# A change to a kernel

A Trainium2 kernel in raw Bass. Each change is traced through the code before it is run; then its result is given, and at the end why.

## The inputs

From the reference program:

~~~python
kernel_name = 'mk_gnn_preln_d4_gnn_r32_d20f0c'
~~~

The reference program's inputs, by name, type and shape:

~~~text
x: float32 [3125, 64]
src: int32 [53125]
dst: int32 [53125]
edge_attr_16: float32 [53125, 16]
edge_attr_64: float32 [53125, 64]
edge_attr_9: float32 [53125, 9]
edge_type_8: int32 [53125]
L0_gnn_W1: float32 [136, 64]
L0_gnn_b1: float32 [64]
L0_gnn_W2: float32 [64, 64]
L0_gnn_b2: float32 [64]
L1_gnn_W: float32 [64, 256]
L1_gnn_W_edge: float32 [16, 256]
L1_gnn_att_src: float32 [4, 64]
L1_gnn_att_dst: float32 [4, 64]
L1_gnn_att_edge: float32 [4, 64]
L1_gnn_bias: float32 [256]
L1_gnn_Wp: float32 [256, 64]
L1_gnn_bp: float32 [64]
L1_gnn_gamma: float32 [64]
L1_gnn_beta: float32 [64]
L2_gnn_W: float32 [64, 64]
L2_gnn_b: float32 [64]
L3_gnn_Wq: float32 [64, 128]
L3_gnn_Cqk: float32 [64, 9, 128]
L3_gnn_Cv: float32 [64, 9, 128]
L3_gnn_k_w1: float32 [64, 64]
L3_gnn_k_b1: float32 [64]
L3_gnn_k_w2: float32 [64, 128]
L3_gnn_k_b2: float32 [128]
L3_gnn_v_w1: float32 [64, 64]
L3_gnn_v_b1: float32 [64]
L3_gnn_v_w2: float32 [64, 128]
L3_gnn_v_b2: float32 [128]
L3_gnn_W_out: float32 [128, 64]
L3_gnn_W_self: float32 [64, 64]
L3_gnn_gamma: float32 [64]
L3_gnn_beta: float32 [64]
~~~

## The kernel

This version passes the check below. Parts that the changes do not touch are left out, as marked.

~~~python
from contextlib import ExitStack
import concourse.bass as bass
from concourse import mybir
F32 = mybir.dt.float32
BF16 = mybir.dt.bfloat16
I32 = mybir.dt.int32
ALU = mybir.AluOpType
ACT = mybir.ActivationFunctionType
AX = mybir.AxisListType
N = 3125
D = 64
E = 53125
PN = 125
NJ = N // PN
W = 128
# ... lines 16 to 21 left out
NW = N + W
# ... lines 23 to 31 left out
        self.eng, self.sem, self.n = eng, sem, 0
# ... lines 33 to 35 left out
    def link(self, ins):
        self.mark(ins)
        self.eng.wait_ge(self.sem, self.n)
class LoopChain:
    def __init__(self, eng, sem, i, steps, done=0):
        self.eng, self.sem, self.at, self.k, self.steps = eng, sem, i * steps, done, steps
    def link(self, ins):
        self.mark(ins)
        self.eng.wait_ge(self.sem, self.at + self.k)
# ... lines 45 to 49 left out
def rounds(n, k):
    return [(a, min(k, n - a)) for a in range(0, n, k)]
def build(nc, A, out):
    with ExitStack() as ctx:
# ... lines 54 to 57 left out
        def tmp(name, shape, dt=F32):
            return layer.enter_context(nc.sbuf_tensor(name, shape, dt))
        def sem(name):
            sems.append(nc.alloc_semaphore(name=name))
            return sems[-1]
# ... lines 63 to 70 left out
        bank = [psum[:, b * 512:(b + 1) * 512] for b in range(8)]
        X = sb("X", [PN, NJ, D])
        H = sb("H", [PN, NJ, D])
        HT_all = sb("HT", [128, N])
        HT = HT_all[0:D, :]
        acc = sb("acc", [128, 3, NW])
# ... lines 77 to 97 left out
        TA = dram("TA", [N, D])
        TB = dram("TB", [NW, D])
        DL = dram("DL", [1, EP], BF16)
        l_x, l_i, l_w0 = sem("l_x"), sem("l_i"), sem("l_w0")
# ... lines 102 to 104 left out
        dr_i = tmp("dr_i", [NT // GT, GT, W], I32)
        dr_f = tmp("dr_f", [NT // GT, GT, W])
        dr_b = tmp("dr_b", [NT // GT, GT, W], BF16)
# ... lines 108 to 114 stand in the diff
                sp.dma_start(base_i[:], A["dst"][0:1, :].partition_broadcast(128)).then_inc(l_i, 16)
                w1d = A["L0_gnn_W1"]
                sp.dma_start(w1[:], w1d[0:2 * D, :].rearrange("(a k) n -> k a n", a=2)).then_inc(l_w0, 16)
# ... lines 118 to 125 left out
                sp.dma_start(TB[N:NW, :], zero[:, 0:D]).then_inc(l_zero, 16)
# ... lines 127 to 131 left out
                sp.wait_ge(l_x, 16)
# ... lines 133 to 147 left out
            def _(dve):
                c = Chain(dve, c_dve)
                c.mark(dve.memset(acc[:], 0.0))
# ... lines 151 to 160 left out
                c.link(dve.tensor_tensor(wedge[:], wedge[:], atte[:], ALU.mult))
                c.mark(dve.tensor_reduce(v16[:], wedge[:], AX.X, ALU.add))
                dve.wait_ge(l_d, 16)
# ... lines 164 to 169 stand in the diff
            c.link(dve.tensor_reduce(st[:, 0, :], src[:], AX.X, ALU.add))
            c.link(dve.tensor_scalar(st[:, 1, :], st[:, 0, :], -1.0 / D, None, ALU.mult))
            c.link(dve.tensor_tensor(XC[:], src[:], bc(1), ALU.add))
            c.link(dve.tensor_tensor(dst[:], XC[:], XC[:], ALU.mult))
            c.link(dve.tensor_reduce(st[:, 2, :], dst[:], AX.X, ALU.add))
# ... lines 175 to 183 left out
        def transpose_steps(pe, s_t, s_free, src=H):
            for r, (j0, n) in enumerate(rounds(NJ, 4)):
# ... lines 186 to 190 left out
        def transposed_copy_steps(act, s_t, s_free, dst=HT):
            for r, (j0, n) in enumerate(rounds(NJ, 4)):
                act.wait_ge(s_t, r + 1)
                act.activation(dst[0:D, j0 * PN:(j0 + n) * PN], bank[r % 2][0:D, 0:n * PN], ACT.Copy).then_inc(s_free, 1)
# ... lines 195 to 220 left out
        def bases_of(eng, i, k):
            _, values = nc.values_load_multi_w_load_instructions(
                base_i[0:1, bass.ds(i * UT + k * GT, GT)], engines=[eng.engine], min_val=0, max_val=N - 1,
# ... lines 224 to 233 left out
        def place_load(dl, eng, i, k, s_dl, s_oT, s_step):
            wait(eng, s_oT, i * UG + (k - DR + 1))
            eng.sem_inc(s_step, 1)
            cols = bass.ds((i * UG + k) * GT * W, GT * W)
            eng.dma_start(dl[:, k % DR, :], DL[:, cols].partition_broadcast(128)).then_inc(s_dl[k % DR], 16)
# ... lines 239 to 241 left out
        def one_hot_ring_step(one, dve, i, k, s_one):
            dve.tensor_tensor(one[:, k * GT:(k + 1) * GT, :], iota_row[:].unsqueeze(1).to_broadcast([128, GT, 128]),
                              dloc[:, bass.ds(i * UT + k * GT, GT)].unsqueeze(2).to_broadcast([128, GT, 128]),
                              ALU.is_equal).then_inc(s_one, 1)
# ... lines 246 to 252 stand in the diff
                c = Chain(dve, n0_dve)
                ln_relu_steps(c, n0_var, n0_std, 1, XC=XC)
            @block.scalar
            def _(act):
                ln_std_step(act, n0_var, n0_std, 1)
# ... lines 258 to 264 stand in the diff
                pe.wait_ge(n0_dve, 8)
                transpose_steps(pe, n0_t, n0_tc)
                for r, (j0, n) in enumerate(rounds(NJ, 4)):
# ... lines 268 to 270 left out
                    for j in range(n):
                        last = pe.matmul(bank[2 + r % 2][0:PN, j * 128:(j + 1) * 128], HT[:, (j0 + j) * PN:(j0 + j + 1) * PN],
                                         w1[:].rearrange("k a n -> k (a n)"), start=True, stop=True)
                    last.then_inc(n0_m, 1)
# ... lines 275 to 282 stand in the diff
        e0_w = [sem(f"e0_w{k}") for k in range(UG)]
        ER = 4
        e0_e = [sem(f"e0_e{k}") for k in range(ER)]
        e0_dl = [sem(f"e0_dl{k}") for k in range(DR)]
        e0_sp, e0_one, e0_oT, e0_rel, e0_P, e0_pre, e0_ms, e0_S, e0_acc = [sem("e0_" + x) for x in
            ("sp", "one", "oT", "rel", "P", "pre", "ms", "S", "acc")]
        ga = tmp("ga0", [128, UT, D])
        win = tmp("win0", [128, UT, D])
        one = tmp("one0", [128, UT, 128])
# ... lines 292 to 297 left out
        MS = D + 5
        e0_ones = sem("e0_ones")
        with nc.Block() as block:
            @block.gpsimd
            def _(pool):
                pool.memset(re[:], 0.0).then_inc(e0_ones, 1)
                pool.memset(msg[:, :, :, D:D + 1], 1.0).then_inc(e0_ones, 1)
                gather_program(ga, pool, TA, D, e0_g, e0_pre)
            @block.sync
            def _(sp):
                def body(i, k):
                    place_load(dl, sp, i, k, e0_dl, e0_oT, e0_sp)
                    cols = bass.ds((i * UG + k) * GT * W, GT * W)
# ... lines 311 to 313 left out
                    sp.dma_start(rel_i[:, k % ER, :], A["rel"][:, cols].partition_broadcast(REL)).then_inc(e0_e[k % ER], 16)
                    sp.dma_start(re[REL:REL + 16, k % ER, :], A["ea16"][:, cols]).then_inc(e0_e[k % ER], 16)
                    window_loads(win, sp, i, k, TB, D, e0_w, e0_P, e0_sp)
# ... lines 317 to 319 left out
            def _(act):
                def messages(i, k):
# ... lines 322 to 326 left out
                    act.activation(msg[:, k % 2, :, D + 1:MS], P[:, :, D:D + 4], ACT.Copy).then_inc(e0_ms, 1)
                    act.activation(edge_a[:, bass.ds(g * GT, GT), :], P[:, :, D:D + 4], ACT.Copy).then_inc(e0_ms, 1)
# ... lines 329 to 331 left out
            def _(pe):
                def sums(i, k):
# ... lines 334 to 336 left out
                    for t in range(GT):
                        last = pe.matmul(bank[4 + k % 2][0:MS, t * 128:(t + 1) * 128], msg[:, k % 2, t, :], one[:, k * GT + t, :],
# ... lines 339 to 359 left out
            def _(dve):
                def add_sums(i, k, starts):
                    g = i * UG + k
                    dve.wait_ge(e0_S, g + 1)
                    for t, b in enumerate(starts):
                        wait(dve, e0_acc, g * GT + t)
                        a = acc[0:MS, 0, bass.ds(b, W)]
                        dve.tensor_tensor(a, a, bank[4 + k % 2][0:MS, t * 128:(t + 1) * 128], ALU.add).then_inc(e0_acc, 1)
# ... lines 368 to 395 left out
        with nc.Block() as block:
            @block.tensor
            def _(pe):
                for r, (j0, n) in enumerate(rounds(NJ, 4)):
# ... lines 400 to 406 stand in the diff
            def _(dve):
                c = Chain(dve, m0_dve)
                c.link(dve.tensor_tensor(X[:], X[:], H[:], ALU.add))
                for r, (j0, n) in enumerate(rounds(NJ, 4)):
                    dve.wait_ge(m0_m, r + 1)
                    P = bank[r % 2][0:PN, 0:n * 128].rearrange("p (j f) -> p j f", j=n)
                    c.mark(dve.tensor_tensor(X[:, j0:j0 + n, :], X[:, j0:j0 + n, :], P[:, :, 0:D], ALU.add))
                    c.mark(dve.tensor_copy(cnt[:, j0:j0 + n], P[:, :, D]))
                    c.mark(dve.tensor_copy(loop_a[:, j0:j0 + n, :], P[:, :, D + 1:MS]))
# ... lines 416 to 443 left out
        def softmax_sems(p, psum_bank):
            sems_of = {x: sem(f"{p}_{x}") for x in ("xc", "xb", "al", "T1", "dT", "f1", "ml", "cr", "cc", "mx", "cm", "less", "pe", "fd", "me",
                                                 "fac", "sub", "ex", "bd")}
            sems_of["bank"] = psum_bank
            return sems_of
        flat = lambda v, heads: v[:, 0:heads, :].rearrange("p h t -> p (h t)")
        rows_of = lambda v, heads: v.unsqueeze(1).to_broadcast([v.shape[0], heads, SG])
# ... lines 451 to 462 left out
            c.link(dve.tensor_tensor_scan(f1[0:R, :], pen[0:R, 0:128], S["bank"][0:R, 0:128], -BIG, ALU.add, ALU.max))
# ... lines 464 to 467 left out
            c.link(dve.tensor_copy(crow[:, 0:heads, 1:SG + 1], S["bank"][0:1, 256:256 + R].rearrange("p (h t) -> p h t", h=heads)))
# ... lines 469 to 475 left out
            c.link(dve.tensor_copy(ccol[0:R, :], S["bank"][0:R, 384:385]))
            c.link(dve.tensor_tensor_scan(f1[0:R, :], pen[0:R, 0:128], S["bank"][0:R, 0:128], ccol[0:R, 0:1], ALU.add, ALU.max))
# ... lines 478 to 488 left out
        def softmax_pe_0(pe, S, q, heads, scores=am):
# ... lines 490 to 494 left out
            pe.transpose(S["bank"][0:R, 128:256], dsth[:, 0:R], ident[:]).then_inc(S["T1"], 1)
# ... lines 496 to 517 left out
        def softmax_act_1(act, S, q, heads):
            act.wait_ge(S["T1"], q + 1)
            act.activation(dT[0:heads * SG, 0:128], S["bank"][0:heads * SG, 128:256], ACT.Copy).then_inc(S["dT"], 1)
# ... lines 521 to 526 left out
        def softmax_act_5(act, S, q, s, fb, nr):
            act.wait_ge(S["fac"], q + 1)
            act.activation(fac[:, s, 0:nr, :], fb[:, 0:nr * SG].rearrange("p (r t) -> p r t", r=nr), ACT.Copy).then_inc(S["ex"], 1)
# ... lines 530 to 539 left out
        def bf16_operands(act, S, i, k, Dw, ob, one, s_one, s_done):
            s, kk = k // KG, k % KG
            act.wait_ge(S["xb"], i * 2 + (s + 1))
            for part in range(3):
                act.activation(Dw[:, k % 2, :, part * 8:(part + 1) * 8],
                               exb[:, s, part, :].rearrange("p (x t) -> p t x", x=8)[:, kk * GT:(kk + 1) * GT, :],
                               ACT.Copy).then_inc(s_done, 1)
            act.wait_ge(s_one, i * UG + (k + 1))
            act.activation(ob[:, k % 2, :], one[:, k * GT:(k + 1) * GT, :].rearrange("p t n -> p (t n)"), ACT.Copy).then_inc(s_done, 1)
# ... lines 549 to 618 left out
        WD = 4 * 64
# ... lines 620 to 632 left out
        asd = tmp("asd", [PN, NJ, 8])
        dw = tmp("dw", [PN, NJ, 8])
        dwb = tmp("dwb", [PN, NJ, 24], BF16)
        zb = tmp("zb", [128, 24], BF16)
        NS = 9
        HY = WD
        TW = HY + 4
# ... lines 640 to 649 stand in the diff
            def _(pool):
                pool.memset(acc[:, 0, :], 0.0).then_inc(n1_p, 1)
                pool.memset(zb[:], 0.0).then_inc(n1_p, 1)
            @block.sync
            def _(sp):
                sp.dma_start(gw[:], A["L1_gnn_W"]).then_inc(n1_l, 16)
                sp.dma_start(att[:, 0], A["L1_gnn_att_src"].rearrange("h c -> (h c)").unsqueeze(0).partition_broadcast(D)).then_inc(n1_l, 16)
                sp.dma_start(att[:, 1], A["L1_gnn_att_dst"].rearrange("h c -> (h c)").unsqueeze(0).partition_broadcast(D)).then_inc(n1_l, 16)
                sp.dma_start(wp[:], A["L1_gnn_Wp"].rearrange("(g p) o -> p g o", g=2)).then_inc(n1_l, 16)
                sp.dma_start(bpb[:], A["L1_gnn_bp"].partition_broadcast(PN)).then_inc(n1_l, 16)
                sp.dma_start(gamma[:], A["L1_gnn_gamma"].partition_broadcast(PN)).then_inc(n1_l, 16)
                sp.dma_start(beta[:], A["L1_gnn_beta"].partition_broadcast(PN)).then_inc(n1_l, 16)
                with nc.allow_non_contiguous_dma(reason="256 floats, a column for each pair of heads"):
# ... lines 663 to 677 stand in the diff
                ln_relu_steps(c, n1_var, n1_std, 1, XC=XC)
                dve.wait_ge(n1_l, 8 * 16)
                for a in range(2):
                    c.link(dve.tensor_tensor(w_att[:], gw[:].rearrange("k (h c) -> k h c", h=4), att[:, a], ALU.mult))
                    c.link(dve.tensor_reduce(wsd[:, a, :], w_att[:], AX.X, ALU.add))
                for g in range(2):
                    c.mark(dve.tensor_scalar(biasb[:, g, :], zero[:, 0:PN], biasc[:, g:g + 1], None, ALU.add))
                dve.wait_ge(n1_pw, 1)
                c.mark(dve.tensor_copy(wT[:], bank[4][:, 0:128].rearrange("p (g k) -> p g k", g=2)))
                dve.wait_ge(n1_pw, 2)
                c.mark(dve.tensor_copy(ww0[:], bank[5][0:D, 0:WD]))
# ... lines 689 to 695 stand in the diff
                dve.tensor_copy(dw[:, :, 0:4], asd[:, :, 4:8]).then_inc(n1_aw, 1)
                dve.tensor_tensor(loop_a[:], loop_a[:], asd[:, :, 0:4], ALU.add).then_inc(n1_aw, 1)
                dve.wait_ge(n1_aw, 2)
                dve.tensor_tensor(loop_a[:], loop_a[:], asd[:, :, 4:8], ALU.add).then_inc(n1_aw, 1)
                dve.wait_ge(n1_aw, 3)
                c.mark(dve.scalar_tensor_tensor(dw[:, :, 4:8], loop_a[:], SLOPE, loop_a[:], ALU.mult, ALU.max))
                dve.wait_ge(n1_dve, c.n)
                c.link(dve.tensor_copy(dwb[:, :, 0:8], dw[:]))
# ... lines 704 to 721 stand in the diff
                for g in range(2):
                    last = pe.transpose(bank[4][:, g * D:(g + 1) * D], gw[:, g * 128:(g + 1) * 128], ident[0:D, 0:D])
                last.then_inc(n1_pw, 1)
                pe.wait_ge(n1_dve, 15)
                c = Chain(pe, n1_pp)
# ... lines 727 to 731 left out
                last.then_inc(n1_pw, 1)
                transpose_steps(pe, n1_t, n1_tc)
                pe.wait_ge(n1_tc, len(rounds(NJ, 4)))
                for j in range(NJ):
# ... lines 736 to 745 stand in the diff
        CT = 32
        CG = CT // GT
# ... lines 748 to 756 left out
        (e1_rows, e1_set, e1_oa, e1_one, e1_ta, e1_oT, e1_P, e1_c, e1_al, e1_T, e1_top, e1_r1, e1_x, e1_e, e1_f0, e1_sum, e1_r2,
         e1_rv, e1_rh, e1_ab, e1_B, e1_ex, e1_wy, e1_ms, e1_ml, e1_S, e1_spec, e1_fix, e1_fold, e1_half, e1_exs, e1_hT, e1_own, e1_acc) = [
            sem("e1_" + x) for x in
            ("rows", "set", "oa", "one", "ta", "oT", "P", "c", "al", "T", "top", "r1", "x", "e", "f0", "sum", "r2",
             "rv", "rh", "ab", "B", "ex", "wy", "ms", "ml", "S", "spec", "fix", "fold", "half", "exs", "hT", "own", "acc")]
        HALF = CT // 2
        ga = tmp("ga1", [128, RG * GT, GW])
        win = tmp("win1", [128, UT, 24], BF16)
        one = HT_all[:, 0:OR * GT * 128].rearrange("p (t n) -> p t n", n=128)
# ... lines 766 to 773 left out
        same = tmp("same", [128, 129])
# ... lines 775 to 805 left out
        with nc.Block() as block:
# ... lines 807 to 816 left out
            def _(sp):
# ... lines 818 to 825 left out
                for g in range(G):
# ... lines 827 to 833 left out
                    for t in range(GT):
                        sp.dma_start(win[:, g % UG * GT + t, :], T1W[bass.ds(starts[t], W), :]).then_inc(e1_w[g % UG], 16)
# ... lines 836 to 838 left out
            def _(act):
# ... lines 840 to 857 left out
                def loop_weights(g):
# ... lines 859 to 862 left out
                    act.activation(msg[:, g % 2, :, D:D + 4], hrow(ex1[:, c % 2, 1, :])[:, :, t0:t0 + GT].rearrange("p h t -> p t h"),
                                   ACT.Copy).then_inc(e1_ml, 1)
# ... lines 865 to 868 left out
                def back_on_edges(c):
# ... lines 870 to 873 left out
                    act.activation(ex1[:, c % 2].rearrange("p a r -> p (a r)"), lt[:, 256:512], ACT.Copy).then_inc(e1_ex, 1)
# ... lines 875 to 967 left out
            def _(dve):
# ... lines 969 to 1003 left out
                def logits(c):
# ... lines 1005 to 1009 left out
                    cols = slice(c * CT, (c + 1) * CT)
# ... lines 1011 to 1116 left out
                def weigh(g):
                    c, t0 = g // CG, g % CG * GT
                    dve.wait_ge(e1_ex, c + 1)
                    if g % CG == 0:
                        if c >= 2:
                            dve.wait_ge(e1_spec, (c - 1) * CG)
                        dve.tensor_tensor(hrow(exs[:, c % 2, :]), hrow(ex1[:, c % 2, 0, :]),
                                          spec[:, c * CT:(c + 1) * CT].unsqueeze(1).to_broadcast([128, 4, CT]), ALU.mult).then_inc(e1_exs, 1)
                    y = ga[:, ring(g):ring(g) + GT, 0:HY].rearrange("p t (h c) -> p t h c", h=4)
                    w = hrow(ex1[:, c % 2, 0, :])[:, :, t0:t0 + GT].rearrange("p h t -> p t h")
                    dve.tensor_tensor(y, y, w.unsqueeze(3).to_broadcast([128, GT, 4, D]), ALU.mult).then_inc(e1_wy, 1)
# ... lines 1128 to 1133 left out
                def add_sums(g):
                    starts = bases_of(dve, g // UG, g % UG)
                    dve.wait_ge(e1_S, g + 1)
                    for t, b in enumerate(starts):
                        if acc_n[0]:
                            dve.wait_ge(e1_acc, acc_n[0])
                        a = acc[0:D + 4, 0, bass.ds(b, W)]
# ... lines 1141 to 1176 left out
        yn = tmp("m1_yn", [PN, NJ, D])
        tab = tmp("m1_tab", [PN, NJ, 2 * D])
        ELU = 2 + 4 * len(rounds(NJ, 4))
        own = lambda j0, n: ytab[:, j0:j0 + n, 0:HY].rearrange("p j (h o) -> p j h o", h=4)
        with nc.Block() as block:
            @block.tensor
            def _(pe):
                for r, (j0, n) in enumerate(rounds(NJ, 4)):
# ... lines 1185 to 1191 stand in the diff
            def _(pool):
                for r, (j0, n) in enumerate(rounds(NJ, 4)):
                    pool.wait_ge(m1_la, r + 1)
                    y = own(j0, n)
                    pool.tensor_tensor(y, y, la[:, j0:j0 + n, :].unsqueeze(3).to_broadcast([PN, n, 4, D]), ALU.mult).then_inc(m1_y, 1)
            @block.vector
            def _(dve):
                c = Chain(dve, m1_dve)
                c.link(dve.tensor_scalar(st[:, 6, :], cnt[:], 0.0, None, ALU.is_equal))
                def with_loops(r):
                    j0, n = rounds(NJ, 4)[r]
                    dve.wait_ge(m1_y, r + 1)
                    c.link(dve.tensor_reduce(yl[:, r % 2, 0:n, :], own(j0, n).rearrange("p j h o -> p j o h"), AX.X, ALU.add))
                    c.link(dve.tensor_tensor(XC[:, j0:j0 + n, :], XC[:, j0:j0 + n, :], yl[:, r % 2, 0:n, :], ALU.add))
                for r, (j0, n) in enumerate(rounds(NJ, 4)):
                    dve.wait_ge(m1_t, r + 1)
                    P = bank[r % 2][0:PN, 0:n * 128].rearrange("p (j f) -> p j f", j=n)
                    c.mark(dve.tensor_tensor(la[:, j0:j0 + n, :], P[:, :, D:D + 4],
                                             st[:, 6, j0:j0 + n].unsqueeze(2).to_broadcast([PN, n, 4]), ALU.add))
                    c.link(dve.tensor_tensor(XC[:, j0:j0 + n, :], P[:, :, 0:D], cb[:].unsqueeze(1).to_broadcast([PN, n, D]), ALU.add))
# ... lines 1212 to 1214 left out
                with_loops(len(rounds(NJ, 4)) - 1)
                assert c.n + 1 == ELU
                bc = lambda v: v[:].unsqueeze(1).to_broadcast([PN, NJ, D])
                c.link(dve.tensor_scalar(tab[:, :, 0:D], XC[:], 0.0, None, ALU.min))
                c.link(dve.tensor_scalar(XC[:], XC[:], 0.0, -1.0, ALU.max, ALU.add))
                c.link(dve.tensor_tensor(H[:], H[:], XC[:], ALU.add))
                dve.wait_ge(m1_act, 1)
                c.link(dve.tensor_tensor(H[:], H[:], tab[:, :, D:2 * D], ALU.add))
                ln_relu_steps(c, m1_var, m1_std, 1, dst=yn, src=H, relu=False, XC=XC)
                c.link(dve.tensor_tensor(yn[:], yn[:], bc(gamma), ALU.mult))
                c.link(dve.tensor_tensor(yn[:], yn[:], bc(beta), ALU.add))
                c.link(dve.tensor_tensor(X[:], X[:], yn[:], ALU.add))
            @block.scalar
            def _(act):
                act.wait_ge(m1_dve, ELU)
                act.activation(tab[:, :, D:2 * D], tab[:, :, 0:D], ACT.Exp).then_inc(m1_act, 1)
                ln_std_step(act, m1_var, m1_std, 1)
        end_of_layer()
        w2t = sb("w2t", [128, D])
        b2b = sb("b2b", [PN, D])
        dis = sb("dis", [PN, NJ])
        F = 128
# ... lines 1237 to 1240 left out
        T2 = dram("T2", [N, D])
        WKV = dram("WKV", [W, NT * 2 * F])
        n2_l, n2_z, n2_dve, n2_var, n2_std, n2_deg, n2_t, n2_tc, n2_o = [sem("n2_" + x) for x in
            ("l", "z", "dve", "var", "std", "deg", "t", "tc", "o")]
        XC = tmp("n2_XC", [PN, NJ, D])
        yn = tmp("n2_yn", [PN, NJ, D])
        with nc.Block() as block:
            @block.gpsimd
            def _(pool):
                pool.memset(w2kv[:], 0.0).then_inc(n2_z, 1)
                pool.memset(acc[:, 0, :], 0.0).then_inc(n2_z, 1)
            @block.vector
            def _(dve):
# ... lines 1254 to 1259 left out
                c.mark(dve.tensor_tensor(yn[:], H[:], dis[:].unsqueeze(2).to_broadcast([PN, NJ, D]), ALU.mult))
# ... lines 1261 to 1268 left out
            def _(pe):
                pe.wait_ge(n2_dve, 11)
                transpose_steps(pe, n2_t, n2_tc, src=yn)
            @block.sync
            def _(sp):
                for half in range(2):
                    sp.dma_start(w2t[half * D:half * D + D, :], A["L2_gnn_WT"]).then_inc(n2_l, 16)
# ... lines 1276 to 1283 left out
                L(b2kv[:, F:2 * F], A["L3_gnn_v_b2"].partition_broadcast(128))
                with nc.allow_non_contiguous_dma(reason="biases as columns"):
# ... lines 1286 to 1292 stand in the diff
        e2_g = [sem(f"e2_g{k}") for k in range(UG)]
        ER = 4
        e2_e = [sem(f"e2_e{k}") for k in range(ER)]
        e2_o = [sem(f"e2_o{k}") for k in range(ER)]
        e2_pad, e2_one, e2_S, e2_acc, e2_H, e2_h, e2_W, e2_v, e2_sp = [sem("e2_" + x) for x in
            ("pad", "one", "S", "acc", "H", "h", "W", "v", "sp")]
        ga = tmp("ga2", [128, UT, D])
        one = tmp("one2", [128, UT, 128])
# ... lines 1301 to 1304 left out
        with nc.Block() as block:
            @block.gpsimd
            def _(pool):
                gather_program(ga, pool, T2, D, e2_g, e2_S)
# ... lines 1309 to 1365 left out
            def _(dve):
                def with_bias(i, k):
# ... lines 1368 to 1371 left out
                    dve.tensor_tensor(wkvo[:, k % ER, :].rearrange("p (t f) -> p t f", t=GT),
                                      kvp(k).rearrange("p (t f) -> p t f", t=GT),
                                      b2kv[:].unsqueeze(1).to_broadcast([128, GT, 2 * F]), ALU.add).then_inc(e2_v, 1)
                def add_sums(i, k):
# ... lines 1376 to 1378 left out
                    for t, b in enumerate(starts):
                        wait(dve, e2_acc, g * GT + t)
                        half = slice(t % 2 * D, t % 2 * D + D)
                        a = acc[half, 0, bass.ds(b, W)]
# ... lines 1383 to 1396 left out
        yn = tmp("m2_yn", [PN, NJ, D])
        with nc.Block() as block:
            @block.tensor
            def _(pe):
                for r, (j0, n) in enumerate(rounds(NJ, 4)):
                    if r >= 2:
                        pe.wait_ge(m2_dve, r - 1)
# ... lines 1404 to 1410 stand in the diff
            def _(dve):
                c = Chain(dve, m2_dve)
                for r, (j0, n) in enumerate(rounds(NJ, 4)):
                    dve.wait_ge(m2_m, r + 1)
                    c.mark(dve.tensor_tensor(yn[:, j0:j0 + n, :], bank[r % 2][0:PN, 0:n * D].rearrange("p (j f) -> p j f", j=n),
                                             dis[:, j0:j0 + n].unsqueeze(2).to_broadcast([PN, n, D]), ALU.mult))
                dve.wait_ge(m2_dve, c.n)
                c.link(dve.tensor_tensor(yn[:], yn[:], b2b[:].unsqueeze(1).to_broadcast([PN, NJ, D]), ALU.add))
                c.link(dve.scalar_tensor_tensor(X[:], yn[:], 0.0, X[:], ALU.max, ALU.add))
# ... lines 1420 to 1423 left out
        w_out = sb("w_out", [F, D])
        w_self = sb("w_self", [D, D])
        gcol = sb("gcol", [D, 1])
        bcol = sb("bcol", [D, 1])
# ... lines 1428 to 1438 stand in the diff
                L = lambda o, i: sp.dma_start(o, i).then_inc(n3_l, 16)
                L(wq[:], A["L3_gnn_Wq"])
                L(w_out[:], A["L3_gnn_W_out"])
                L(w_self[:], A["L3_gnn_W_self"])
                with nc.allow_non_contiguous_dma(reason="biases as columns"):
                    L(gcol[:], A["L3_gnn_gamma"].rearrange("a f -> f a"))
                    L(bcol[:], A["L3_gnn_beta"].rearrange("a f -> f a"))
# ... lines 1446 to 1457 stand in the diff
                n = 0
                pool.memset(sel_b[0:8, :], 1.0).then_inc(n3_p, 1)
                n += 1
                pool.wait_ge(n3_p, n)
                pool.affine_select(out=sel_b[0:8, :], in_=sel_b[0:8, :], compare_op=ALU.is_ge, fill=0.0, base=0,
                                   pattern=[[1, 128]], channel_multiplier=-16).then_inc(n3_p, 1)
                n += 1
                pool.wait_ge(n3_p, n)
                pool.affine_select(out=sel_b[0:8, :], in_=sel_b[0:8, :], compare_op=ALU.is_ge, fill=0.0, base=15,
                                   pattern=[[-1, 128]], channel_multiplier=16).then_inc(n3_p, 1)
                pool.memset(acc[:, 0:2, :], 0.0).then_inc(n3_p, 1)
# ... lines 1469 to 1474 stand in the diff
                ln_relu_steps(c, n3_var, n3_std, 1, XC=XC)
                c.link(dve.tensor_scalar(dst_i[:], dst_i[:], 0, None, ALU.max))
                dve.wait_ge(n3_p, 5)
            @block.scalar
            def _(act):
                ln_std_step(act, n3_var, n3_std, 1)
                transposed_copy_steps(act, n3_t, n3_tc)
                for r, (j0, n) in enumerate(rounds(NJ, 4)):
                    act.wait_ge(n3_q, r + 1)
                    act.activation(tab[:, j0:j0 + n, :], bank[2 + r % 2][0:PN, 0:n * 128].rearrange("p (j f) -> p j f", j=n),
                                   ACT.Copy).then_inc(n3_qc, 1)
            @block.tensor
            def _(pe):
                pe.wait_ge(n3_dve, 8)
                transpose_steps(pe, n3_t, n3_tc)
                pe.wait_ge(n3_l, NL3 * 16)
                for r, (j0, n) in enumerate(rounds(NJ, 4)):
                    pe.wait_ge(n3_tc, r + 1)
                    if r >= 2:
                        pe.wait_ge(n3_qc, r - 1)
                    for j in range(n):
                        last = pe.matmul(bank[2 + r % 2][0:PN, j * 128:(j + 1) * 128], HT[:, (j0 + j) * PN:(j0 + j + 1) * PN],
                                         wq[:], start=True, stop=True)
                    last.then_inc(n3_q, 1)
# ... lines 1499 to 1504 left out
        (e3_one, e3_oa, e3_X, e3_z, e3_wq, e3_V, e3_ev, e3_s, e3_S, e3_acc, e3_M, e3_Mx, e3_i, e3_pad) = [
            sem("e3_" + x) for x in
            ("one", "oa", "X", "z", "wq", "V", "ev", "s", "S", "acc", "M", "Mx", "i", "pad")]
# ... lines 1508 to 1513 left out
        one = tmp("one3", [128, OR * GT, 128])
# ... lines 1515 to 1525 left out
        qg = acc[:, 2, 0:QR * GT * F].rearrange("p (t f) -> p t f", f=F)
# ... lines 1527 to 1539 left out
        with nc.Block() as block:
# ... lines 1541 to 1559 left out
            def _(sp):
# ... lines 1561 to 1565 left out
                def body(i, k):
                    if lag(i, k, 0):
                        g = i * UG + k
                        cols = bass.ds(g * GT * W, GT * W)
                        wait(sp, e3_z, g - 1)
                        sp.dma_start(shb[0:D, k % 2], A["ea9"][0:NS:2, cols].partition_broadcast(D)).then_inc(e3_e[k % 2], 16)
                        sp.dma_start(shb[D:128, k % 2, 0:NZ - 1], A["ea9"][1:NS:2, cols].partition_broadcast(D)).then_inc(e3_e[k % 2], 16)
# ... lines 1573 to 1577 left out
            def _(act):
# ... lines 1579 to 1588 left out
                def weights(i, k):
# ... lines 1590 to 1593 left out
                    act.activation(ob[:, k % 2, :], one[:, k % OR * GT:(k % OR + 1) * GT, :].rearrange("p t n -> p (t n)"),
                                   ACT.Copy).then_inc(e3_Mx, 1)
                    act.wait_ge(S3["xb"], i * 2 + (s + 1))
                    for part in range(3):
                        act.activation(D3[:, k % 2, :, part * 8:(part + 1) * 8],
                                       exb[:, s, part, :].rearrange("p (x t) -> p t x", x=8)[:, kk * GT:(kk + 1) * GT, :],
                                       ACT.Copy).then_inc(e3_Mx, 1)
# ... lines 1601 to 1677 left out
            def _(dve):
# ... lines 1679 to 1690 left out
                def keys_and_values(i, k):
# ... lines 1692 to 1705 left out
                    dve.tensor_reduce(am3[:, s].rearrange("p (h t) -> p t h", h=8)[:, kk * GT:(kk + 1) * GT, :],
                                      kt.rearrange("p (t h c) -> p t h c", t=GT, h=8), AX.X, ALU.add).then_inc(e3_s, 1)
                def values(i, k):
# ... lines 1709 to 1713 left out
                    dve.tensor_tensor(M3[:, k % 2].rearrange("p t (h c) -> p t h c", h=8),
                                      vw[:, k * GT:(k + 1) * GT, :].rearrange("p t (h c) -> p t h c", h=8),
                                      w.unsqueeze(3).to_broadcast([128, GT, 8, 16]), ALU.mult).then_inc(e3_M, 1)
                def add_sums(i, k, half, starts):
# ... lines 1718 to 1720 left out
                    for t in range(2 * half, 2 * half + 2):
# ... lines 1722 to 1728 left out
                        a = acc[:, 0:2, bass.ds(b, W)]
# ... lines 1730 to 1777 left out
        m3_r, m3_b, m3_u, m3_m, m3_c, m3_dve, m3_sd, m3_t, m3_x, m3_o, m3_s = [sem("m3_" + x) for x in
            ("r", "b", "u", "m", "c", "dve", "sd", "t", "x", "o", "s")]
        OT = tmp("OT", [D, N])
        OC = tmp("OC", [D, N])
        sq = tmp("sq", [D, N])
# ... lines 1783 to 1789 stand in the diff
            def _(dve):
# ... lines 1791 to 1800 stand in the diff
                c.link(dve.tensor_scalar(bn[:, 1:2], bn[:, 0:1], -1.0 / N, None, ALU.mult))
                c.link(dve.tensor_scalar(OC[:], OT[:], bn[:, 1:2], None, ALU.add))
                dve.wait_ge(m3_q, 1)
                c.link(dve.tensor_scalar(bn[:, 3:4], bn[:, 2:3], 1.0 / N, EPS, ALU.mult, ALU.add))
# ... lines 1805 to 1807 left out
                c.link(dve.tensor_scalar(OT[:], OC[:], bn[:, 6:7], bcol[:, 0:1], ALU.mult, ALU.add))
                for r, (j0, n) in enumerate(rounds(NJ, 4)):
                    dve.wait_ge(m3_t, r + 1)
                    dve.tensor_tensor(X[:, j0:j0 + n, :], X[:, j0:j0 + n, :],
                                      bank[4 + r % 2][0:PN, 0:n * D].rearrange("p (j f) -> p j f", j=n), ALU.add).then_inc(m3_x, 1)
            @block.tensor
            def _(pe):
                pe.wait_ge(m3_s, 32)
                def denominators(n):
# ... lines 1817 to 1823 stand in the diff
                        denominators(n + 1)
# ... lines 1825 to 1832 stand in the diff
                        pe.wait_ge(m3_x, r - 1)
                    for j in range(n):
                        last = pe.transpose(bank[4 + r % 2][0:PN, j * D:(j + 1) * D], OT[:, (j0 + j) * PN:(j0 + j + 1) * PN],
                                            ident[0:D, 0:D])
                    last.then_inc(m3_t, 1)
            @block.scalar
# ... lines 1839 to 1845 stand in the diff
                act.wait_ge(m3_dve, 4)
                act.activation(bn[:, 4:5], bn[:, 3:4], ACT.Sqrt).then_inc(m3_sd, 1)
            @block.sync
# ... lines 1849 to 1855 stand in the diff
                sp.wait_ge(m3_o, 16 * len(rounds(NJ, 4)))
        end_of_layer()
def kernel(**inputs):
# ... lines 1859 to 1880 left out
    out = nc.dram_tensor("out_x", (N, D), F32, kind="ExternalOutput").ap()
    build(nc, aps, out)
    return run(nc, [arrays], core_ids=[0]).results[0]["out_x"]
~~~

## The check

Each version is built for the chip and then run in the instruction-level simulator with its race detector on. The run must end, and the outputs must be finite and agree with the reference within bounds. A version can fail by a data race, a semaphore race, a deadlock, NaN or inf, wrong values, a read of memory that it has not written, or a refusal by the build. The simulator fills memory that was never written with NaN and refuses most reads of bytes that still belong to an earlier tile.

## Change 1, to the kernel above

~~~diff
--- before.py
+++ after.py
@@ -108,7 +108,7 @@
         with nc.Block() as block:
             @block.sync
             def _(sp):
-                sp.dma_start(X[:], A["x"].rearrange("(j p) f -> p j f", p=PN)).then_inc(l_x, 16)
+                sp.dma_start(X[:], A["x"].rearrange("(p j) f -> p j f", p=PN)).then_inc(l_x, 16)
                 sp.dma_start(dr_i[:], A["dst_rows"].rearrange("(p t) e -> p t e", t=GT)).then_inc(l_d, 16)
                 sp.dma_start(src_i[:], A["src"]).then_inc(l_i, 16)
                 sp.dma_start(dst_i[:], A["dst"]).then_inc(l_i, 16)
@@ -164,6 +164,7 @@
                 c.link(dve.tensor_copy(dr_f[:], dr_i[:]))
                 c.mark(dve.tensor_tensor(dr_b[:], dr_f[:], dr_f[:, :, 0:1].to_broadcast([NT // GT, GT, W]), ALU.subtract))
         layer.close()
+        node_cols = lambda v: v[:, 0:N].rearrange("c (p j) -> c j p", j=NJ)
         def ln_relu_steps(c, s_var, s_std, n, dst=H, src=X, relu=True, XC=None):
             dve = c.eng
             bc = lambda r: st[:, r, :].unsqueeze(2).to_broadcast([PN, NJ, D])
@@ -246,7 +247,7 @@
         n0_dve, n0_var, n0_std, n0_t, n0_tc, n0_m, n0_mc, n0_o = [sem("n0_" + x) for x in
             ("dve", "var", "std", "t", "tc", "m", "mc", "o")]
         XC = tmp("n0_XC", [PN, NJ, D])
-        tab = tmp("n0_tab", [PN, NJ, 2 * D])
+        tab = tmp("n0_tab", [PN, 2, NJ, D])
         with nc.Block() as block:
             @block.vector
             def _(dve):
@@ -258,7 +259,8 @@
                 transposed_copy_steps(act, n0_t, n0_tc)
                 for r, (j0, n) in enumerate(rounds(NJ, 4)):
                     act.wait_ge(n0_m, r + 1)
-                    act.activation(tab[:, j0:j0 + n, :], bank[2 + r % 2][0:PN, 0:n * 128].rearrange("p (j f) -> p j f", j=n),
+                    act.activation(tab[:, :, j0:j0 + n, :].rearrange("p a j f -> p j a f"),
+                                   bank[2 + r % 2][0:PN, 0:n * 128].rearrange("p (j a f) -> p j a f", j=n, a=2),
                                    ACT.Copy).then_inc(n0_mc, 1)
             @block.tensor
             def _(pe):
@@ -275,8 +277,8 @@
             @block.sync
             def _(sp):
                 sp.wait_ge(n0_mc, len(rounds(NJ, 4)))
-                sp.dma_start(TA.rearrange("(j p) f -> p j f", p=PN), tab[:, :, 0:D]).then_inc(n0_o, 16)
-                sp.dma_start(TB[0:N, :].rearrange("(j p) f -> p j f", p=PN), tab[:, :, D:2 * D]).then_inc(n0_o, 16)
+                sp.dma_start(TA.rearrange("(p j) f -> p j f", p=PN), tab[:, 0]).then_inc(n0_o, 16)
+                sp.dma_start(TB[0:N, :].rearrange("(p j) f -> p j f", p=PN), tab[:, 1]).then_inc(n0_o, 16)
                 sp.wait_ge(n0_o, 32)
         layer.close()
         e0_g = [sem(f"e0_g{k}") for k in range(UG)]
@@ -400,7 +402,7 @@
                     if r >= 2:
                         pe.wait_ge(m0_f, r - 1)
                     for j in range(n):
-                        last = pe.matmul(bank[r % 2][0:PN, j * 128:j * 128 + MS], acc[0:MS, 0, (j0 + j) * PN:(j0 + j + 1) * PN],
+                        last = pe.matmul(bank[r % 2][0:PN, j * 128:j * 128 + MS], node_cols(acc[0:MS, 0])[:, j0 + j, :],
                                          w2x[:], start=True, stop=True)
                     last.then_inc(m0_m, 1)
             @block.vector
@@ -640,10 +642,11 @@
         GW = TW + D
         T1 = dram("T1", [N, GW])
         ytab = acc[0:PN, 1:3, :].rearrange("p a n -> p (a n)")[:, 0:NJ * TW].rearrange("p (j f) -> p j f", f=TW)
+        trow = tmp("trow", [PN, NJ, GW])
         T1W = dram("T1W", [NW, 24], BF16)
-        n1_l, n1_dve, n1_var, n1_std, n1_t, n1_tc, n1_pw, n1_aw, n1_m, n1_o, n1_pp, n1_p, n1_y, n1_ye, n1_yo = [sem("n1_" + x) for x in
-            ("l", "dve", "var", "std", "t", "tc", "pw", "aw", "m", "o", "pp", "p", "y", "ye", "yo")]
-        LOOPS = 28
+        n1_l, n1_dve, n1_var, n1_std, n1_t, n1_tc, n1_pw, n1_aw, n1_m, n1_o, n1_pp, n1_p, n1_y, n1_ye, n1_own = [sem("n1_" + x) for x in
+            ("l", "dve", "var", "std", "t", "tc", "pw", "aw", "m", "o", "pp", "p", "y", "ye", "own")]
+        LOOPS = 29
         XC = tmp("n1_XC", [PN, NJ, D])
         with nc.Block() as block:
             @block.gpsimd
@@ -663,15 +666,12 @@
                     sp.dma_start(biasc[:], A["L1_gnn_bias"].rearrange("a (g p) -> (a p) g", g=2)).then_inc(n1_l, 16)
                 sp.wait_ge(n1_p, 2)
                 sp.dma_start(T1W[N:NW, :], zb[:]).then_inc(n1_o, 16)
-                sp.wait_ge(n1_dve, 8)
-                sp.dma_start(T1.rearrange("(j p) f -> p j f", p=PN)[:, :, TW:GW], H[:]).then_inc(n1_o, 16)
                 sp.wait_ge(n1_dve, LOOPS)
-                sp.dma_start(T1W[0:N, :].rearrange("(j p) f -> p j f", p=PN), dwb[:]).then_inc(n1_o, 16)
+                sp.dma_start(T1W[0:N, :].rearrange("(p j) f -> p j f", p=PN), dwb[:]).then_inc(n1_o, 16)
                 for j0, n in rounds(NJ, 4):
-                    sp.wait_ge(n1_ye, (j0 + n + 1) // 2)
-                    sp.wait_ge(n1_yo, (j0 + n) // 2)
-                    sp.dma_start(T1.rearrange("(j p) f -> p j f", p=PN)[:, j0:j0 + n, 0:TW], ytab[:, j0:j0 + n, :]).then_inc(n1_o, 16)
-                sp.wait_ge(n1_o, (3 + len(rounds(NJ, 4))) * 16)
+                    sp.wait_ge(n1_ye, j0 + n)
+                    sp.dma_start(T1.rearrange("(p j) f -> p j f", p=PN)[:, j0:j0 + n, :], trow[:, j0:j0 + n, :]).then_inc(n1_o, 16)
+                sp.wait_ge(n1_o, (2 + len(rounds(NJ, 4))) * 16)
             @block.vector
             def _(dve):
                 c = Chain(dve, n1_dve)
@@ -689,7 +689,7 @@
                 c.link(dve.tensor_tensor(cb[:], bpb[:], bank[7][0:PN, 0:D], ALU.add))
                 dve.wait_ge(n1_m, 1)
                 c.link(dve.tensor_copy(asd[:], bank[6][0:PN, 0:NJ * 8].rearrange("p (j f) -> p j f", j=NJ)))
-                c.link(dve.tensor_copy(ytab[:, :, HY:TW], asd[:, :, 0:4]))
+                c.link(dve.tensor_copy(trow[:, :, HY:TW], asd[:, :, 0:4]))
                 c.link(dve.tensor_scalar(st[:, 6, :], cnt[:], 1.0, None, ALU.max))
                 c.link(dve.reciprocal(st[:, 7, :], st[:, 6, :]))
                 c.link(dve.tensor_tensor(loop_a[:], loop_a[:], st[:, 7, :].unsqueeze(2).to_broadcast([PN, NJ, 4]), ALU.mult))
@@ -704,18 +704,19 @@
                 for q in (1, 2):
                     c.link(dve.tensor_tensor(dw[:], dw[:], dwb[:, :, q * 8 - 8:q * 8], ALU.subtract))
                     c.link(dve.tensor_copy(dwb[:, :, q * 8:q * 8 + 8], dw[:]))
+                c.link(dve.tensor_copy(trow[:, :, TW:GW], H[:]))
                 assert c.n == LOOPS
-                for j in range(1, NJ, 2):
-                    dve.wait_ge(n1_y, j + 1)
-                    dve.tensor_copy(ytab[:, j, 0:HY], bank[j % 4][0:PN, 0:HY]).then_inc(n1_yo, 1)
                 dve.wait_ge(n1_p, 2)
+                dve.wait_ge(n1_ye, NJ)
+                dve.tensor_copy(ytab[:, :, 0:HY], trow[:, :, 0:HY]).then_inc(n1_own, 1)
+                dve.wait_ge(n1_own, 1)
             @block.scalar
             def _(act):
                 ln_std_step(act, n1_var, n1_std, 1)
                 transposed_copy_steps(act, n1_t, n1_tc)
-                for j in range(0, NJ, 2):
+                for j in range(NJ):
                     act.wait_ge(n1_y, j + 1)
-                    act.activation(ytab[:, j, 0:HY], bank[j % 4][0:PN, 0:HY], ACT.Copy).then_inc(n1_ye, 1)
+                    act.activation(trow[:, j, 0:HY], bank[j % 4][0:PN, 0:HY], ACT.Copy).then_inc(n1_ye, 1)
             @block.tensor
             def _(pe):
                 pe.wait_ge(n1_l, 8 * 16)
@@ -736,10 +737,10 @@
                     last = pe.matmul(bank[6][0:PN, j * 8:(j + 1) * 8], HT[:, j * PN:(j + 1) * PN],
                                      wsd[:].rearrange("k a h -> k (a h)"), start=True, stop=True)
                 last.then_inc(n1_m, 1)
-                pe.wait_ge(n1_dve, 17)
+                pe.wait_ge(n1_dve, 16)
                 for j in range(NJ):
                     if j >= 4:
-                        pe.wait_ge(n1_ye if j % 2 == 0 else n1_yo, (j - 4) // 2 + 1)
+                        pe.wait_ge(n1_ye, j - 3)
                     pe.matmul(bank[j % 4][0:PN, 0:HY], HT[:, j * PN:(j + 1) * PN], ww0[:], start=True, stop=True).then_inc(n1_y, 1)
         layer.close()
         G = NT // GT
@@ -1185,7 +1186,7 @@
                     if r >= 2:
                         pe.wait_ge(m1_la, r - 1)
                     for j in range(n):
-                        last = pe.transpose(bank[r % 2][0:PN, j * 128:j * 128 + D + 4], acc[0:D + 4, 0, (j0 + j) * PN:(j0 + j + 1) * PN],
+                        last = pe.transpose(bank[r % 2][0:PN, j * 128:j * 128 + D + 4], node_cols(acc[0:D + 4, 0])[:, j0 + j, :],
                                             ident[0:D + 4, 0:D + 4])
                     last.then_inc(m1_t, 1)
             @block.gpsimd
@@ -1286,7 +1287,7 @@
                     L(b1kv[0:D, :], A["L3_gnn_v_b1"].rearrange("a f -> f a"))
                     L(b1kv[D:F, :], A["L3_gnn_k_b1"].rearrange("a f -> f a"))
                 sp.wait_ge(n2_dve, 11)
-                sp.dma_start(T2.rearrange("(j p) f -> p j f", p=PN), yn[:]).then_inc(n2_o, 16)
+                sp.dma_start(T2.rearrange("(p j) f -> p j f", p=PN), yn[:]).then_inc(n2_o, 16)
                 sp.wait_ge(n2_o, 16)
                 sp.wait_ge(n2_l, 11 * 16)
         layer.close()
@@ -1404,7 +1405,7 @@
                     for j in range(n):
                         cols = slice((j0 + j) * PN, (j0 + j + 1) * PN)
                         o = bank[r % 2][0:PN, j * D:(j + 1) * D]
-                        pe.matmul(o, acc[:, 0, cols], w2t[:], start=True, stop=False)
+                        pe.matmul(o, node_cols(acc[:, 0])[:, j0 + j, :], w2t[:], start=True, stop=False)
                         last = pe.matmul(o, HT[:, cols], w2t[0:D, :], start=False, stop=True)
                     last.then_inc(m2_m, 1)
             @block.vector
@@ -1428,11 +1429,12 @@
         sel_b = sb("sel_b", [24, 128])
         XX = dram("XX", [N, 2 * D])
         QW = dram("QW", [N, F])
-        n3_l, n3_p, n3_dve, n3_var, n3_std, n3_t, n3_tc, n3_q, n3_qc, n3_o = [sem("n3_" + x) for x in
-            ("l", "p", "dve", "var", "std", "t", "tc", "q", "qc", "o")]
+        n3_l, n3_p, n3_dve, n3_var, n3_std, n3_t, n3_tc, n3_q, n3_qc, n3_o, n3_x = [sem("n3_" + x) for x in
+            ("l", "p", "dve", "var", "std", "t", "tc", "q", "qc", "o", "x")]
         NL3 = 9
         XC = tmp("n3_XC", [PN, NJ, D])
         tab = tmp("n3_tab", [PN, NJ, 2 * D])
+        twice = tmp("n3_twice", [PN, NJ, 2, D])
         with nc.Block() as block:
             @block.sync
             def _(sp):
@@ -1446,12 +1448,11 @@
                 for m, w in ((ckv[:, :, 0:F], "Cqk"), (ckv[:, :, F:2 * F], "Cv")):
                     L(m[0:D, :, :], A["L3_gnn_" + w][:, 0:NS:2, :])
                     L(m[D:128, 0:NZ - 1, :], A["L3_gnn_" + w][:, 1:NS:2, :])
-                sp.wait_ge(n3_dve, 8)
-                for a in range(2):
-                    sp.dma_start(XX.rearrange("(j p) f -> p j f", p=PN)[:, :, a * D:(a + 1) * D], H[:]).then_inc(n3_o, 16)
+                sp.wait_ge(n3_x, 1)
+                sp.dma_start(XX.rearrange("(p j) f -> p j f", p=PN), twice[:].rearrange("p j a f -> p j (a f)")).then_inc(n3_o, 16)
                 sp.wait_ge(n3_qc, len(rounds(NJ, 4)))
-                sp.dma_start(QW.rearrange("(j p) f -> p j f", p=PN), tab[:]).then_inc(n3_o, 16)
-                sp.wait_ge(n3_o, 3 * 16)
+                sp.dma_start(QW.rearrange("(p j) f -> p j f", p=PN), tab[:]).then_inc(n3_o, 16)
+                sp.wait_ge(n3_o, 2 * 16)
                 sp.wait_ge(n3_l, NL3 * 16)
             @block.gpsimd
             def _(pool):
@@ -1469,6 +1470,8 @@
                 n += 2
                 pool.wait_ge(n3_p, n)
                 pool.memset(ckv[D:128, NZ - 1, :], 0.0).then_inc(n3_p, 1)
+                pool.wait_ge(n3_dve, 8)
+                pool.tensor_copy(twice[:], H[:].unsqueeze(2).to_broadcast([PN, NJ, 2, D])).then_inc(n3_x, 1)
             @block.vector
             def _(dve):
                 c = Chain(dve, n3_dve)
@@ -1783,7 +1786,7 @@
         osum = tmp("osum", [D, 8])
         rden = tmp("rden", [128, 2, 512])
         bn = tmp("bn", [D, 8])
-        CH = rounds(N, 512)
+        CH = rounds(NJ, 4)
         m3_q = sem("m3_q")
         with nc.Block() as block:
             @block.vector
@@ -1791,10 +1794,11 @@
                 c = Chain(dve, m3_r)
                 for n, (a, w) in enumerate(CH):
                     dve.wait_ge(m3_b, n + 1)
-                    r = rden[:, n % 2, 0:w]
-                    c.link(dve.tensor_scalar(r, bank[n % 2][:, 0:w], 1e-16, None, ALU.add))
+                    r = rden[:, n % 2, 0:w * PN]
+                    c.link(dve.tensor_scalar(r, bank[n % 2][:, 0:w * PN], 1e-16, None, ALU.add))
                     c.link(dve.reciprocal(r, r))
-                    dve.tensor_tensor(acc[:, 0, a:a + w], acc[:, 0, a:a + w], r, ALU.mult).then_inc(m3_u, 1)
+                    v = node_cols(acc[:, 0])[:, a:a + w, :]
+                    dve.tensor_tensor(v, v, r.rearrange("c (j p) -> c j p", j=w), ALU.mult).then_inc(m3_u, 1)
                 dve.wait_ge(m3_c, len(CH))
                 c = Chain(dve, m3_dve)
                 c.link(dve.tensor_reduce(bn[:, 0:1], osum[:, 0:len(CH)], AX.X, ALU.add))
@@ -1817,7 +1821,8 @@
                     a, w = CH[n]
                     if n >= 2:
                         pe.wait_ge(m3_u, n - 1)
-                    pe.matmul(bank[n % 2][:, 0:w], sel_b[:], acc[0:24, 1, a:a + w], start=True, stop=True).then_inc(m3_b, 1)
+                    pe.matmul(bank[n % 2][:, 0:w * PN], sel_b[:], node_cols(acc[0:24, 1])[:, a:a + w, :],
+                              start=True, stop=True).then_inc(m3_b, 1)
                 denominators(0)
                 for n, (a, w) in enumerate(CH):
                     if n + 1 < len(CH):
@@ -1825,8 +1830,9 @@
                     pe.wait_ge(m3_u, n + 1)
                     if n >= 2:
                         pe.wait_ge(m3_c, n - 1)
-                    pe.matmul(bank[2 + n % 2][0:D, 0:w], w_self[:], HT[:, a:a + w], start=True, stop=False)
-                    pe.matmul(bank[2 + n % 2][0:D, 0:w], w_out[:], acc[:, 0, a:a + w], start=False, stop=True).then_inc(m3_m, 1)
+                    o = bank[2 + n % 2][0:D, 0:w * PN]
+                    pe.matmul(o, w_self[:], HT[:, a * PN:(a + w) * PN], start=True, stop=False)
+                    pe.matmul(o, w_out[:], node_cols(acc[:, 0])[:, a:a + w, :], start=False, stop=True).then_inc(m3_m, 1)
                 pe.wait_ge(m3_dve, 7)
                 for r, (j0, n) in enumerate(rounds(NJ, 4)):
                     if r >= 2:
@@ -1839,7 +1845,7 @@
             def _(act):
                 for n, (a, w) in enumerate(CH):
                     act.wait_ge(m3_m, n + 1)
-                    act.activation(OT[:, a:a + w], bank[2 + n % 2][0:D, 0:w], ACT.Copy,
+                    act.activation(OT[:, a * PN:(a + w) * PN], bank[2 + n % 2][0:D, 0:w * PN], ACT.Copy,
                                    accum_out=osum[:, n:n + 1]).then_inc(m3_c, 1)
                 act.wait_ge(m3_dve, 2)
                 act.activation(sq[:], OT[:], ACT.Square, bias=bn[:, 1:2], accum_out=bn[:, 2:3]).then_inc(m3_q, 1)
@@ -1849,7 +1855,7 @@
             def _(sp):
                 for part in (1, 2):
                     sp.dma_start(sel_b[8 * part:8 * part + 8, :], sel_b[0:8, :]).then_inc(m3_s, 16)
-                o = out.rearrange("(j p) f -> p j f", p=PN)
+                o = out.rearrange("(p j) f -> p j f", p=PN)
                 for r, (j0, n) in enumerate(rounds(NJ, 4)):
                     sp.wait_ge(m3_x, r + 1)
                     sp.dma_start(o[:, j0:j0 + n, :], X[:, j0:j0 + n, :]).then_inc(m3_o, 16)
~~~

### Trace

1. Hunks in order.
- `X` load: node index `j*125+p` becomes `p*25+j`.
- New `node_cols`: a strided view of `acc` columns.
- n0 `tab` becomes `[PN,2,NJ,D]`; the ScalarE copy from banks 2/3 is 4-D; `TA`/`TB` stores follow.
- m0 matmul reads `node_cols(acc[0:MS,0])`.
- n1: new `trow [PN,NJ,GW]`; `n1_yo` becomes `n1_own`; `LOOPS` 29; one `T1` store per round; `n1_o` target lowered; VectorE writes `trow` columns `HY:TW` and `TW:GW`; ScalarE evacuates all 25 products; VectorE copies `trow` to `ytab`; TensorE waits `n1_dve` 16 instead of 17 and `n1_ye` at `j-3`.
- m1 transpose, `T2` store, m2 matmul: new order.
- n3: `twice`, `n3_x`, one `XX` store, `n3_o` target 32.
- m3: `CH = rounds(NJ,4)`, widths `w*PN`, strided `acc`; output store in the new order.

2. Node mapping. Tile element `[p,j]` is now node `p*25+j`. `node_cols(v)[:, j, :]` has offset j, step 25, count 125, so column p is node `p*25+j`; the largest is 124*25+24 = 3124 < N. The edge phases index `acc` by `bass.ds(b, W)` with node bases, and the DRAM tables by node row. `TA`, `TB`, `T1`, `T1W`, `T2`, `XX`, `QW` and `out` all move to `(p j)`, so row r is still node r. `HT` column `j*125+p` comes from `H[p,j]` (for m2 from `yn[p,j]`), which matches the strided `acc` slice in m2 and m3. Other node-order users, if any, lie in lines left out.

3. n0 copy. Bank column `j*128 + a*64 + f` comes from `w1` as `k (a n)`. It is read as `p j a f` and written to `tab[p,a,j0+j,f]`; both shapes are `[125,n,2,64]`, three free dimensions. Destination steps are 64, 1600 and 1 elements, inside the row of 3200 and below the 16-bit step limit. `tab[:,0]` is the old `0:D` half and `tab[:,1]` the old `D:2D` half. `n0_mc` still ends at 7.

4. Legality of strided TensorE operands. In m0 and m2 the stationary operand has 125 columns at step 25, fp32. In m3 the moving operand is `[c, w, 125]` with steps 1 and 25, inside the `acc` row. The output is 4*125 = 500 fp32 at most, within one bank. The Trainium skill, "SBUF — State Buffer", states that later dimensions are element steps along the partition, and that is the meaning intended here. Partition steps are unchanged.

5. Is bank 4, 5, 6 or 7, or `ww0`, exposed by `pe.wait_ge(n1_dve, 16)`? Count the chain. Layer norm gives 8, since other engines wait at 8 for `H`. Two rounds of `w_att`/`wsd` give 9–12. `biasb` gives 13, 14. `wT` gives 15, agreeing with `pe.wait_ge(n1_dve, 15)`. `ww0` gives 16, `cb` 17, `asd` 18, the `HY:TW` copy 19, then 20–22, `dw` 23, `dwb` 24, four links 25–28. That matches the old `LOOPS = 28`, and the added copy makes 29, so the assert holds. The matmuls after the wait read `ww0` (count 16) and `HT`, and write banks 0–3. `cb` reads bank 7, which they do not touch. The value 16 covers `ww0`. Because `wT`, `ww0` and `cb` are marks without a wait between them, 16 names `ww0` only if VectorE completes them in queue order; the Trainium skill, "PSUM — Partial Sum Buffer", gives VectorE a strict FIFO queue, and `ww0` is issued only after `n1_pw` reaches 2. Reuse of banks 0/1 after the transposes is closed by `pe.wait_ge(n1_tc, 7)`.

6. Bank ring in n1. For j=0..3 there is no wait. At j=4 TensorE waits `n1_ye >= 1`, the copy of j=0 out of bank 0. At j=13 it waits 10, the copy of j=9, bank 1 for both. At j=24 it waits 21, the copy of j=20, bank 0. ScalarE waits `n1_y >= j+1` before each read. `n1_ye` has a single producer and ends at 25. TensorE needs VectorE only to count 16, which needs `n1_pw` 2, issued earlier: no cycle.

7. Writers of `trow` before the `T1` store. GW = 260+64 = 324. Columns 0:256 come from ScalarE, 256:260 from count 19, 260:324 from count 29: all covered, and the column ranges are disjoint across engines. The sync engine waits `n1_dve >= 29`, then `n1_ye >= j0+n`: 4, 8, …, 24, 25. The removed `sp.wait_ge(n1_dve, 8)` is implied by 29. `n1_o` receives `zb`, `dwb` and 7 rounds: 9*16 = 144, equal to `(2+7)*16`.

8. `ytab`. The final copy waits `n1_ye >= 25` and writes `0:HY` for all j; `dve.wait_ge(n1_own, 1)` holds the block until it lands. The concurrent DMA only reads `trow`. Columns `HY:TW` of `ytab` are no longer written under that name; the printed reader, `own`, takes `0:HY` alone. The pool memset touches `acc[:,0,:]`, and `ytab` lies in planes 1–2.

9. Space. `trow` adds 25*324*4 = 32,400 bytes per partition in n1, and `twice` adds 12,800 in n3. Known residents are `X`, `H`, `HT`, `acc`: 6,400+6,400+12,500+39,036 = 64,336 bytes. The remaining allocations are left out, so the total cannot be formed; both tiles are freed at `layer.close()`.

10. n3. GpSimd waits `n3_dve >= 8`, the end of the layer norm, reads `H` with a zero-step dimension and writes `twice`, both in SBUF. Its preceding memset writes `ckv`, a different tensor. VectorE waits `n3_p >= 5`, reached before the new wait, and count 8 does not depend on GpSimd in the printed lines. The sync engine waits `n3_x >= 1`. `n3_o` gets two stores, 32. Each `XX` row is `H` twice, as the two old stores gave.

11. m3. `CH` is (0,4), (4,4), …, (24,1): 7 entries, the same count as `rounds(3125,512)`, so `osum[:,0:7]` and the `m3_c` waits hold. For n=0 bank 0 column `j*125+p` is the denominator of node `p*25+j`; `r` as `c j p` matches `v`. For n=6, a=24, w=1, width 125, `OT` columns 3000:3125. Chunks touch disjoint j, though interleaved in address: TensorE reads j in a..a+3 after `m3_u >= n+1` while VectorE writes j in a+4..a+7. No element is shared, but the address ranges overlap, so the outcome depends on the detector tracking elements; the Trainium skill does not say how it does so. Both matmuls into `o` use the order `j p`, and `OT` slices of 125 transpose back to `X[:, j]`. Batch statistics do not depend on order.

12. Weighing. No printed line yields a certain fault. The possible ones, in order: a race report on the interleaved `acc` columns in m3, SBUF space for `trow`, an unseen node-order user. The riskiest new access is the read of `ww0` under the lowered wait, closed by `c.mark(dve.tensor_copy(ww0[:], ...))` being count 16. The forecast is a pass.

Verdict before the run: it passes the check (chance of passing: 77 in 100).

### Result

The version failed with a data race.

~~~text
RaceCondition: Serialization hazard (Pool instruction with Q7 core 0 writing SBUF partitions 64-79 then Pool instruction with Q7 core 4 writing SBUF partitions 64-79): the earlier instruction is Pool instruction #1294 and engine Pool is only synchronized with Pool instructions through #1293 when the current instruction issues; two Q7 cores both reading, or both writing, the same 16 SBUF partitions at the same time can corrupt data and hang the Pool engine (seen on trn2 hardware). Make the Pool engine wait for the earlier instruction's completion before it issues the current one.
Earlier instruction:
I-22571 :  PL Memset wait:S[n3_p]>=4 out=[dt.float32@ckv_set+82944:[[1280, 64], [1, 256]]] mode=Const constant=0  update:S[n3_p]++1
Current instruction:
I-22573 :  PL TensorCopy wait:S[n3_dve]>=8 out=[dt.float32@n3_twice_set:[[3200, 125], [1, 3200]]] in=[dt.float32@H_set:[[1600, 125], [64, 25], [0, 2], [1, 64]]]  update:S[n3_x]++1
~~~

## Trying a fix

The earlier instruction, the Memset I-22571, is `pool.memset(ckv[D:128, NZ - 1, :], 0.0)`, issued at `n3_p` 4 and raising it to 5. Q7 cores count from the operand's start partition, 64, so core 0 writes partitions 64-79. The current one, the TensorCopy I-22573 into `twice`, was added by the change. It starts at partition 0, so core 4 writes 64-79. Its only wait, `pool.wait_ge(n3_dve, 8)`, follows VectorE's layer norm, while VectorE waits for `n3_p` 5 only later. Nothing proves the memset finished, though the tensors differ. A repair can make Pool wait for `n3_p` 5 before the copy. That keeps the copy on its engine. The other printed pairs of Pool memsets, in n1 and e0, start at partition 0 and need no such wait.

~~~diff
--- before.py
+++ after.py
@@ -1471,4 +1471,6 @@
                 pool.wait_ge(n3_p, n)
                 pool.memset(ckv[D:128, NZ - 1, :], 0.0).then_inc(n3_p, 1)
+                n += 1
+                pool.wait_ge(n3_p, n)
                 pool.wait_ge(n3_dve, 8)
                 pool.tensor_copy(twice[:], H[:].unsqueeze(2).to_broadcast([PN, NJ, 2, D])).then_inc(n3_x, 1)
~~~

At that point `n` is 4, so the new wait is for 5, which the `ckv` memset itself supplies. Pool then issues the copy only after that memset completes. No cycle arises, because the memset depends on Pool work alone and VectorE's wait for 5 is unchanged. No count or space moves. What remains is a fault hidden behind this one, chiefly the interleaved `acc` columns in m3 or a node-order user in left-out lines; a pass is still likely. Chance of passing: 86 in 100.

The patched version passed the check.

The run confirms that the Pool wait ends the reported hazard and that no further fault fails the check; the patched version was not run on a chip. The patch cures the fault, since the copy now follows the memset's completion. It gives up only their overlap; the whole change stays. The cause's "The other printed pairs of Pool memsets, in n1 and e0" leaves out n2, whose `w2kv[:]` and `acc[:, 0, :]` also start at partition 0.

## Why change 1 failed

What decides is the message's rule: two Q7 cores may not both write, or both read, the same 16 partitions at once, whichever tensors they touch. The Trainium skill, "GPSIMD Engine Reference", adds that consecutive Pool instructions are no barrier between the cores. Before the change the `ckv` memset was the last Pool instruction of its block, so no Pool instruction of that block followed it. On trn2, whether the two cores meet depends on timing.

The trace in hindsight. Step 10 stood at the right pair and closed it wrongly: "Its preceding memset writes `ckv`, a different tensor." It took disjoint bytes as enough on GpSimd, and neither compared the start partitions nor asked whether a wait of GpSimd covers the memset, though both are printed.

The same step says `n3_p >= 5` is "reached before the new wait". The memset was only issued earlier; nothing made GpSimd observe its completion. Step 12 then left this access out of its ranking. Its "No printed line yields a certain fault" is false: the two Pool instructions and the waits around them are printed, and nothing there orders the copy after the memset. The riskiest new access was this copy, not the read of `ww0`.

The counts in steps 5 to 7, 9 and 11 hold on recount. Step 5 slips in calling `wT`, `ww0` and `cb` "marks without a wait between them": `cb` is a `c.link`, and `dve.wait_ge(n1_pw, 2)` stands between `wT` and `ww0`; the count 16 for `ww0` is unaffected. The risks step 12 named (interleaved `acc` columns in m3, space for `trow`, an unseen node-order user, the wait at 16) all stand in the patched version, so the check accepts them; their behaviour on a chip was not run.

To carry over. When a GpSimd instruction is added behind another, compare their start partitions and ranges even if the tensors differ. The cores are counted from each operand's start partition. Where both write, or both read, shared partitions from different starts, look for a wait that covers the earlier instruction, such as one on its own completion semaphore, or an explicit drain; a wait on another engine's count covers it only if that engine was ordered after its completion first.
